# A change to a kernel

A Trainium2 kernel in raw Bass. Each change is traced through the code before it is run; then its result is given, and at the end why.

## The inputs

The reference program's inputs, by name, type and shape:

~~~text
x: float32 [3125, 256]
src: int32 [53125]
dst: int32 [53125]
edge_type_4: int32 [53125]
L0_gnn_W: float32 [256, 256]
L0_gnn_a_l: float32 [1, 4, 64]
L0_gnn_a_r: float32 [1, 4, 64]
L0_ffn_attention_mask: float32 [8, 1, 1, 256]
L0_ffn_wr: float32 [256, 1]
L0_ffn_br: float32 [1]
L0_ffn_w1: float32 [256, 1024]
L0_ffn_b1: float32 [1024]
L0_ffn_w2: float32 [1024, 256]
L0_ffn_b2: float32 [256]
L1_gnn_self_W: float32 [256, 256]
L1_gnn_self_b: float32 [256]
L1_gnn_rel_W: float32 [4, 256, 256]
L1_ffn_router_w: float32 [8, 256]
L1_ffn_w1: float32 [8, 256, 256]
L1_ffn_b1: float32 [8, 256]
L1_ffn_w2: float32 [8, 256, 256]
L1_ffn_b2: float32 [8, 256]
~~~

## The kernel

This version passes the check below. Parts that the changes do not touch are left out, as marked.

~~~python
import itertools
from contextlib import ExitStack
import concourse.bass as bass
from concourse import mybir
ALU = mybir.AluOpType
ACT = mybir.ActivationFunctionType
AX = mybir.AxisListType.X
F32 = mybir.dt.float32
F16 = mybir.dt.float16
BF16 = mybir.dt.bfloat16
I32 = mybir.dt.int32
U16 = mybir.dt.uint16
# ... lines 13 to 15 left out
E = 53125
D = 256
NP = 125
NT = N // NP
EC = E // NP
HEADS = 4
# ... lines 22 to 29 left out
PAIR = 256
PAIRS = (E + NT * (PAIR - 1)) // PAIR
COLS = 2 * PAIRS
GRP = 8
GROUPS = COLS // GRP
TILES_B = (E + NT * 127) // 128
GROUPS_B = (TILES_B + GRP - 1) // GRP
COLS_B = GROUPS_B * GRP
QUADS = GRP // 2
DEEP = 3
# ... lines 40 to 46 stand in the diff
RANK_PHASE = MARK_PHASES + TOTAL_PHASES
B_PHASE = 16
B_STEPS = 17
B_END = B_PHASE + 2 * B_STEPS
# ... lines 51 to 56 stand in the diff
AW = 260
U5 = 5
SPANS = ((0, 112), (112, NP))
# ... lines 60 to 63 left out
LOW = 2048
# ... lines 65 to 71 left out
MOE_TILES = (2 * N + EXP * 127) // 128
MOE_BODY = 14
# ... lines 74 to 83 left out
    def up(self):
        self.n += 1
        return 1
class Floor:
    def __init__(self, nc, at):
        self.nc, self.at = nc, at
    def tile(self, name, shape, dt=F32):
        size = 2 if dt in (F16, BF16, U16) else 4
        for n in shape[1:]:
            size *= n
        t = self.nc.alloc_sbuf_tensor_at(name, list(shape), dt, offset=self.at)
        self.at += (size + 31) // 32 * 32
        assert self.at <= 229344, (name, self.at)
        return t
def build(nc, x, src, dst, etype, W, a_l, a_r, wr, br, w1, b1, w2, b2,
          self_W, self_b, rel_W, router, mw1, mb1, mw2, mb2, out):
    ctx = ExitStack()
    sem = lambda name: ctx.enter_context(nc.semaphore(name))
    sems = lambda name, n: [sem(f"{name}_{k}") for k in range(n)]
    ps = ctx.enter_context(nc.psum_tensor("ps", [128, 8, 512], F32))
# ... lines 104 to 111 stand in the diff
    ident, ones, before, upto, lower, iota_n = (base.tile(n, [128, 128]) for n in ("ident", "ones", "before", "upto", "lower", "iota_n"))
    iota_c, iota_r = base.tile("iota_c", [128, COLS], F16), base.tile("iota_r", [128, 128], F16)
    zeros_e = base.tile("zeros_e", [128, NT * CHAINS + 1], F16)
    row_f = base.tile("row_f", [128, 1])
    xa = base.tile("xa", [NP, NT, D])
    acc = base.tile("acc", [NP, NT * AW])
    acc3 = acc[:, :].rearrange("p (t c) -> p t c", c=AW)
    gath = base.tile("gath", [128, RING, AW])
    hot_at = base.at
# ... lines 121 to 126 left out
    words = {"a": 1, "b": 2}
    unit, units, cols = {"a": PAIR, "b": 128}, {"a": PAIRS, "b": COLS_B}, {"a": COLS, "b": COLS_B}
    local = {g: base.tile(f"local_{g}", [128, cols[g]]) for g in "ab"}
    index = {g: base.tile(f"index_{g}", [128, cols[g]], I32) for g in "ab"}
    acc_at = {g: base.tile(f"acc_at_{g}", [1, units[g]], I32) for g in "ab"}
# ... lines 132 to 135 left out
    low = Floor(nc, base.at)
    keys = {g: low.tile(f"key_{g}", [NP, EC], I32) for g in "ab"}
# ... lines 138 to 147 left out
    plan = {g: low.tile(f"plan_{g}", [NP, 4, EC]) for g in "ab"}
    plans_at = low.at
    src_f, dst_f, typed_f, tmp_e = (low.tile(n, [NP, EC]) for n in ("src_f", "dst_f", "typed_f", "tmp_e"))
    tile_f, pos = ({g: low.tile(f"{n}_{g}", [NP, EC]) for g in "ab"} for n in ("tile_f", "pos"))
    local_f = low.tile("local_f", [NP, EC])
    key_f, oth_f = {"a": src_f, "b": dst_f}, {"a": dst_f, "b": typed_f}
    above_b, mark_b, unmark_b, ones_b = (low.tile(n, [128, 128], BF16) for n in ("above_b", "mark_b", "unmark_b", "ones_b"))
    early = {"a": Floor(nc, hot_at), "b": Floor(nc, h_at)}
    totals = {g: early[g].tile(f"totals_{g}", [1, NT, CHAINS]) for g in "ab"}
    prefix = {g: early[g].tile(f"prefix_{g}", [1, NT * CHAINS + 1]) for g in "ab"}
    bases = {g: early[g].tile(f"bases_{g}", [1, NT, CHAINS]) for g in "ab"}
    cnt, whole, shift = (low.tile(n, [1, NT]) for n in ("cnt", "whole", "shift"))
    ends = low.tile("ends", [1, 2, NT])
    end_col = low.tile("end_col", [NT, 2])
    reach = {g: early[g].tile(f"reach_{g}", [NT, units[g]]) for g in "ab"}
    plans_end = low.at
    unit_tile = low.tile("unit_tile", [1, COLS_B])
    assert early["a"].at <= hot_at + 4 * RING * NP and early["b"].at <= h_end
    in_tile = {g: m.bitcast(BF16)[:, 0:NT * EC].rearrange("p (q e) -> p q e", e=EC) for g, m in (
        ("a", acc[:, :]), ("b", xa[:, :, :].rearrange("p t d -> p (t d)")))}
# ... lines 168 to 175 stand in the diff
    hot_t = low.tile("hot_t", [NP, 2, GRP, 128], BF16)
    hle = low.tile("hle", [128, 2, GRP * HEADS])
    score = low.tile("score", [128, 2, 2, GRP * HEADS])
    expo = low.tile("expo", [128, 2, GRP * HEADS])
    mid = Floor(nc, base.at)
    wide = mid.tile("wide", [128, NT * D])
    self_s = mid.tile("self_s", [128, 2, D])
    sb_s = mid.tile("sb_s", [NP, D])
    moe_at = mid.at
# ... lines 185 to 187 left out
    mid.at = plans_at
# ... lines 189 to 199 left out
    br_s = mid.tile("br_s", [NP, 1])
    assert b1_s_at >= low.at
    junk_d = mid.tile("junk_d", [NP, D])
    digits = mid.tile("digits", [128, len(CHOICE)], I32)
    found, tried, digit = (mid.tile(n, [128, 1], I32) for n in ("found", "tried", "digit"))
    votes, chosen, positive, sign, wanted, limit = (mid.tile(n, [128, 1]) for n in ("votes", "chosen", "positive", "sign", "wanted", "limit"))
    over, level, run = (mid.tile(n, [NP, NT]) for n in ("over", "level", "run"))
    junk = hot[:, :, :].rearrange("p s n -> p (s n)").bitcast(BF16)[:, 0:N]
    dinv = mid.tile("dinv", [NP, NT, HEADS])
# ... lines 209 to 215 stand in the diff
    mw2_s = end.tile("mw2_s", [128, EXP * 2 * D])
    r_s = end.tile("r_s", [EXP, D])
# ... lines 218 to 232 left out
    at_w1, at_w2 = (end.tile(n, [1, MOE_TILES], I32) for n in ("at_w1", "at_w2"))
# ... lines 234 to 238 left out
    hot_er = gath[:, :, :].rearrange("p s c -> p (s c)")[0:NP, 0:NT * 128].bitcast(F16).rearrange("p (j r) -> p j r", r=128)
    hot_ec = wide[0:NP, 0:2 * NT * MOE_TILES].bitcast(F16).rearrange("p (k t v c) -> p k t v c", k=2, v=2, c=MOE_TILES)
    w1_flat = w1b[:, :, :].rearrange("p e n -> p (e n)")
# ... lines 242 to 248 stand in the diff
    rank_made, rank_read = sem("rank_made"), sem("rank_read")
    ends_turned, reach_ready, reach_summed = sem("ends_turned"), sem("reach_ready"), sem("reach_summed")
    planned, slots_ready, tail_spread = sem("sorts_planned"), sem("slots_ready"), sem("tail_spread")
    var_ready, root_done, norm_ready = sem("var_ready"), sem("root_done"), sem("norm_ready")
# ... lines 253 to 261 stand in the diff
    parts_ready, gm_ready = sem("hl_parts_ready"), sem("gm_ready")
    s_gath = sems("gathered", RING)
    hot_ready, hot_turned, hot_copied = sem("hot_ready"), sem("hot_turned"), sem("hot_copied")
    picked, pick_summed, scored, exp_done = sem("picked"), sem("pick_summed"), sem("scored"), sem("exp_done")
    rows_weighed = sem("rows_weighed")
    summed = {g: sem(f"pairs_summed_{g}") for g in "ab"}
    added = {g: sem(f"pairs_added_{g}") for g in "ab"}
    acc_normed, x1_made, x_added, dotted = sem("acc_normed"), sem("x1_made"), sem("x_added"), sem("dotted")
    wcol_ready, wcol_turned, wrow_ready, w_stored, wall_in = (
        sem(n) for n in ("wcol_ready", "wcol_turned", "wrow_ready", "w_stored", "wall_in"))
    up_made, gelu_done, down_made, ffn_copied, b2_added, x2_made = (
        sem(n) for n in ("up_made", "gelu_done", "down_made", "ffn_copied", "b2_added", "x2_made"))
    y_made, y_copied = sem("y_made"), sem("y_copied")
    rel_hot, self_made, self_added = sem("rel_hot"), sem("self_made"), sem("self_added")
    rs_turned, rt_copied = sem("rs_turned"), sem("rt_copied")
    third_summed, x3_made, router_centered = sem("third_summed"), sem("x3_made"), sem("router_centered")
    logit_made, logit_ready, prob_exp = (sem(n) for n in ("logit_made", "logit_ready", "prob_exp"))
    routed, route_made = sem("routed"), sem("route_made")
    er_col, er_row, er_hot, nodes_made = (sem(n) for n in ("er_col", "er_row", "er_hot", "nodes_made"))
    moe_ready = sem("moe_ready")
    turned, first_done, second_done, gelu_e, rows_in, staged, y_done = (
        sem(n) for n in ("turned", "first_done", "second_done", "gelu_e", "rows_in", "staged", "y_done"))
    y_put = sems("y_put", MOE_BODY)
    y_in, combined, out_stored = sems("y_in", SETS), sem("combined"), sem("out_stored")
    iota_p = ps[:, 3, 0:128]
# ... lines 287 to 307 left out
    def setup_pool(p):
        p.memset(ones[:, :], 1.0).then_inc(pool_step, pn.up())
        p.wait_ge(pool_step, pn.n)
        for tile, op, cm in ((ident, ALU.is_equal, -1), (before, ALU.is_gt, -1), (upto, ALU.is_ge, -1), (lower, ALU.is_gt, 1)):
            p.affine_select(tile[:, :], ones[:, :], pattern=[[-cm, 128]], compare_op=op, fill=0.0, base=0, channel_multiplier=cm)
        for tile, n in ((iota_c, COLS), (iota_r, 128), (iota_n, 128)):
            p.iota(tile[:, :], [[1, n]], base=0, channel_multiplier=0, allow_small_or_imprecise_dtypes=True)
        p.iota(row_f[:, :], [[1, 1]], base=0, channel_multiplier=1, allow_small_or_imprecise_dtypes=True)
        p.iota(away[:, :], [[1, 1]], base=0, channel_multiplier=AWAY, allow_small_or_imprecise_dtypes=True)
        p.memset(ones_b[:, :], 1.0)
        p.memset(prefix["a"][:, 0:1], 0.0)
# ... lines 319 to 324 stand in the diff
        s.dma_start(keys["b"][:, :], ev(dst)).then_inc(dst_in, 16)
        for lo, hi in SPANS:
            s.dma_start(xa[lo:hi, :, :], x_rows[lo:hi, :, :]).then_inc(x_in, 16)
        s.dma_start(type_i[:, :], ev(etype)).then_inc(typ_in, 16)
# ... lines 329 to 335 stand in the diff
            for k, a in ((0, a_r), (4, a_l)):
                s.dma_start(a_bd[(h % 2) * HD:(h % 2 + 1) * HD, h // 2, k + h:k + h + 1],
                            a[0, h, :].rearrange("(d o) -> d o", o=1)).then_inc(a_in, 16)
    plan_bank = lambda g, h: ps[:, {"a": 4, "b": 6}[g] + h, :]
    def marks_vector(v):
        v.wait_ge(pool_ready, CONSTS)
# ... lines 342 to 357 left out
    def chain_bases(v, g, n):
        v.wait_ge(totals_made, n + 1)
        for h, (lo, m) in enumerate(CHAIN_HALVES):
# ... lines 361 to 378 left out
        v.scalar_tensor_tensor(shift[:, :], shift[:, :], float(unit[g]), first[:, :, 0], ALU.mult, ALU.subtract).then_inc(vector_step, vn.up())
        v.wait_ge(vector_step, vn.n)
        v.tensor_tensor(bases[g][:, :, :], first, shift[:, :].unsqueeze(2).to_broadcast([1, NT, CHAINS]), ALU.add).then_inc(bases_ready, 1)
    def chain_totals(t, g, n, half):
        lo, m = CHAIN_HALVES[half]
# ... lines 384 to 389 left out
    def rank_step(t, g, n, i):
# ... lines 391 to 394 left out
        for h, (lo, m) in enumerate(CHAIN_HALVES):
# ... lines 396 to 401 left out
            t.matmul(bank, mark_b[0:NP, 0:NP], at(i), start=False, stop=(i == PSTEPS - 1), skip_group_check=True).then_inc(rank_made, 1)
    def read_rank(v, g, n, i):
        for h, (lo, m) in enumerate(CHAIN_HALVES):
# ... lines 405 to 407 left out
    def finish_places(v, g, n):
        v.wait_ge(rank_read, 2 * PSTEPS * (n + 1))
        row, column = plan[g][:, 0, :], plan[g][:, 1, :]
        v.tensor_scalar(column, pos[g][:, :], 1.0 / 128, -63.5 / 128, ALU.mult, ALU.add)
        v.scalar_tensor_tensor(local_f[:, :], tile_f[g][:, :], -float(NP), key_f[g][:, :], ALU.mult, ALU.add).then_inc(vector_step, vn.up())
        v.wait_ge(vector_step, vn.n)
        v.tensor_scalar(column, column, BIG, BIG, ALU.add, ALU.subtract).then_inc(vector_step, vn.up())
        v.wait_ge(vector_step, vn.n)
        v.scalar_tensor_tensor(row, column, -128.0, pos[g][:, :], ALU.mult, ALU.add).then_inc(vector_step, vn.up())
    def finish_words(v):
        low_bits, high_bits = plan["a"][:, 2, :], plan["a"][:, 3, :]
        v.tensor_scalar(high_bits.bitcast(I32), local_f[:, :], 2.0 * 2 ** 23, 4.0 * 2 ** 23, ALU.mult, ALU.add)
        v.tensor_scalar(tmp_e[:, :], oth_f["a"][:, :], float(LOW), 15.0 * LOW, ALU.is_ge, ALU.mult).then_inc(vector_step, vn.up())
# ... lines 421 to 430 stand in the diff
        v.tensor_scalar(tmp_e[:, :], oth_f["b"][:, :], 1.0 / LOW, -(LOW - 1) / 2 / LOW, ALU.mult, ALU.add).then_inc(vector_step, vn.up())
        v.wait_ge(vector_step, vn.n)
        v.tensor_scalar(tmp_e[:, :], tmp_e[:, :], BIG, BIG, ALU.add, ALU.subtract).then_inc(vector_step, vn.up())
        v.wait_ge(vector_step, vn.n)
        v.scalar_tensor_tensor(pay2, tmp_e[:, :], -float(LOW), oth_f["b"][:, :], ALU.mult, ALU.add)
        v.tensor_scalar(local_f[:, :], local_f[:, :], 1.0, None, ALU.add).then_inc(vector_step, vn.up())
# ... lines 437 to 444 stand in the diff
        t.matmul(plan_bank(g, 0)[0:NT, 0:1], ends[:, n, :], ones[0:1, 0:1], start=True, stop=True).then_inc(ends_turned, 1)
    def unit_tiles_tensor(t, g, n):
        t.wait_ge(reach_ready, n + 1)
        t.matmul(plan_bank(g, 0)[0:1, 0:units[g]], ones[0:NT, 0:1], reach[g][:, :], start=True, stop=True).then_inc(reach_summed, 1)
    def reach_vector(v, g, n):
# ... lines 450 to 452 left out
        v.tensor_scalar(reach[g][:, :], iota_c[0:NT, 0:units[g]], -MARK / unit[g], end_col[:, n:n + 1], ALU.add, ALU.is_ge).then_inc(reach_ready, 1)
    def unit_tiles_vector(v, g, n):
        v.wait_ge(reach_summed, n + 1)
        tiles = unit_tile[:, 0:units[g]]
        v.tensor_scalar(tiles, plan_bank(g, 0)[0:1, 0:units[g]], float(NT - 1), None, ALU.min).then_inc(vector_step, vn.up())
# ... lines 458 to 460 left out
        v.tensor_scalar(acc_at[g][:, :], tiles, float(AW), None, ALU.mult).then_inc(vector_step, vn.up())
# ... lines 462 to 487 left out
    def h_steps_scalar(a):
        a.wait_ge(norm_ready, 1)
        for step in range(H_SLOTS):
            t = step
            if t < NT:
                if t >= U5:
                    a.wait_ge(x_turned, t - U5 + 1)
                a.activation(xs[:, t % U5, :], flat(xa, t), ACT.Identity, bias=nmr[:, t:t + 1], scale=rstd[:, t:t + 1]).then_inc(x_normed, 1)
# ... lines 496 to 502 left out
            if t >= 0:
# ... lines 504 to 507 left out
                if t == 0:
                    a.wait_ge(pool_ready, HRL)
                a.copy(hrl[0:NP, t, :], ps[0:NP, 2 + t % 2, D:264]).then_inc(h_copied, 1)
            yield
    def h_weights_tensor(t_eng):
        t_eng.wait_ge(pool_ready, CONSTS)
# ... lines 514 to 543 left out
            yield
    def h_sync(s):
        for t in range(NT):
# ... lines 547 to 598 stand in the diff
    def close_sort(t, g):
        for k in range(words[g]):
            ins = t.matmul(ps[:, 6 + k, 0:COLS], zeros_e[0:NP, 0:128], iota_c[0:NP, :], start=False, stop=True, skip_group_check=True)
        ins.then_inc(sort_closed, 1)
    def unpack_words(v):
        word, low_i = hi_s[:, :], local["a"][:, :].bitcast(I32)
        v.wait_ge(sort_closed, 1)
        v.wait_ge(words_back, 16)
        v.tensor_tensor(word, word, ps[:, 6, 0:COLS], ALU.add).then_inc(vector_step, vn.up())
        v.wait_ge(vector_step, vn.n)
        v.tensor_scalar(index["a"][:, :], word.bitcast(I32), 20, LOW, ALU.logical_shift_right, ALU.bitwise_and)
        v.tensor_scalar(low_i, word.bitcast(I32), 13, LOW - 1, ALU.logical_shift_right, ALU.bitwise_and).then_inc(vector_step, vn.up())
        v.wait_ge(vector_step, vn.n)
        v.tensor_tensor(index["a"][:, :], index["a"][:, :], low_i, ALU.bitwise_or).then_inc(slots_ready, 1)
        v.tensor_scalar(word.bitcast(I32), word.bitcast(I32), 24, 127, ALU.logical_shift_right, ALU.bitwise_and).then_inc(vector_step, vn.up())
        v.wait_ge(vector_step, vn.n)
        v.tensor_scalar(local["a"][:, :], word.bitcast(I32), -2.0, None, ALU.add).then_inc(vector_step, vn.up())
# ... lines 616 to 627 left out
    def sort_a_pool(p):
        p.wait_ge(words_ready, 1)
        p.wait_ge(slots_cleared, 64)
        for c in range(SENT):
            if c >= RING:
                p.wait_ge(s_gath[c % RING], 16 * (c // RING))
            p.indirect_dma_start(slot_tab, bass.IndirectOffsetOnAxis(ap=sent_to[:, c:c + 1], axis=0),
                                 sent_word[:, c:c + 1], None).then_inc(s_gath[c % RING], 16)
    def send_words(p, lo, hi):
        if lo == 0:
            p.wait_ge(words_ready, 2)
        for c in range(lo, hi):
            slot = c % RING
            p.wait_ge(s_gath[slot], 16 * (sent_by(slot) + groups_in(slot) + c // RING))
            p.indirect_dma_start(slot_tab_b, bass.IndirectOffsetOnAxis(ap=sent_to_b[:, c:c + 1], axis=0),
                                 sent_word_b[:, c:c + 1], None).then_inc(s_gath[slot], 16)
# ... lines 644 to 650 stand in the diff
        v.wait_ge(vector_step, vn.n)
        v.tensor_tensor(index["b"][:, :], index["b"][:, :], high_b[:, :], ALU.bitwise_or)
        v.tensor_scalar(hi_b[:, :], hi_b[:, :], 0, 127, ALU.logical_shift_right, ALU.bitwise_and).then_inc(vector_step, vn.up())
        v.wait_ge(vector_step, vn.n)
        v.tensor_scalar(high_b[:, :].bitcast(F32), hi_b[:, :], 0.0, None, ALU.add).then_inc(vector_step, vn.up())
# ... lines 656 to 662 stand in the diff
    def left_scores(v):
        parts = hl_parts[:, :].rearrange("p (t h c) -> p t h c", t=NT, h=HEADS)
# ... lines 665 to 676 left out
    def front_vector(v):
# ... lines 678 to 697 left out
        v.wait_ge(vector_step, vn.n)
        norm_sums(v, ALL)
# ... lines 700 to 707 stand in the diff
                unit_tiles_vector(v, "a", 0)
            if i == A_STEPS - 2:
                left_scores(v)
        unpack_words(v)
    def front_scalar(a):
        a.wait_ge(pool_ready, CONSTS)
        h_weights_scalar(a)
        norm_root(a, 1, ALL)
        a.wait_ge(planned, 1)
# ... lines 717 to 723 stand in the diff
        for half in range(2):
            chain_totals(t, "a", 0, half)
# ... lines 726 to 729 left out
        t.wait_ge(planned, 1)
        open_sort(t, "a")
# ... lines 732 to 738 stand in the diff
        close_sort(t, "a")
    def plan_b_vector(v, k):
        if k < MARK_PHASES:
            per = -(-NT // MARK_PHASES)
            if k == 0:
                v.wait_ge(typ_in, 16)
                v.tensor_copy(tmp_e[:, :], type_i[:, :]).then_inc(vector_step, vn.up())
                v.wait_ge(vector_step, vn.n)
                yield
                v.scalar_tensor_tensor(typed_f[:, :], tmp_e[:, :], float(N), src_f[:, :], ALU.mult, ALU.add)
                v.memset(prefix["b"][:, 0:1], 0.0)
                tile_numbers(v, "b")
                v.wait_ge(x_normed, NT)
                yield
            for q in range(k * per, min(NT, (k + 1) * per)):
                mark_tiles(v, "b", q, q + 1)
                yield
        elif k == RANK_PHASE:
            for _ in range(3):
                yield
            chain_bases(v, "b", 1)
# ... lines 760 to 771 left out
    def plan_b_tensor(t, k, late):
# ... lines 773 to 782 left out
        if k == B_PHASE and not late:
            t.wait_ge(planned, 2)
            open_sort(t, "b")
    def gather_group(p, k, table, width, g):
        per = GRP * 128 // unit[g]
        if k == TAIL:
            p.wait_ge(tail_spread, words[g])
# ... lines 790 to 797 left out
    def attention_pool(p):
        p.wait_ge(gm_ready, 1)
        p.partition_all_reduce(gmax[:, :], gm[:, :], 128, RMAX).then_inc(pool_ready, 1)
# ... lines 801 to 805 left out
    def spread_tail(v, g):
        at = slice(GRP * TAIL, cols[g])
        rows = {"a": hi_s.bitcast(I32), "b": high_b}[g][:, 0:cols[g] - GRP * TAIL]
        v.tensor_scalar(rows, local[g][:, at], 0.0, away[:, 0:1], ALU.is_lt, ALU.mult).then_inc(vector_step, vn.up())
        v.wait_ge(vector_step, vn.n)
        v.tensor_tensor(index[g][:, at], index[g][:, at], rows, ALU.add).then_inc(tail_spread, 1)
    def one_hots(v, k, g, ready):
        if k >= DEEP:
            v.wait_ge(summed[g], GRP * 128 // unit[g] * (k - DEEP + 1))
        at = local[g][:, k * GRP:(k + 1) * GRP]
        v.tensor_tensor(hot[:, ring(k):ring(k) + GRP, :], iota_p[:, 0:NP].unsqueeze(1).to_broadcast([128, GRP, NP]),
                        at.unsqueeze(2).to_broadcast([128, GRP, NP]), ALU.is_equal).then_inc(ready, 1)
# ... lines 818 to 821 left out
        at = acc[:, bass.ds(offset, width)]
# ... lines 823 to 832 left out
    def attention_vector(v):
        hr_max = gmax[:, :].unsqueeze(1).to_broadcast([128, GRP, HEADS])
        v.wait_ge(slots_ready, 1)
        v.wait_ge(pool_ready, GMAX)
        v.tensor_copy(iota_p, iota_n[:, :]).then_inc(vector_step, vn.up())
        v.wait_ge(vector_step, vn.n)
        for k in range(2):
            one_hots(v, k, "a", hot_ready)
        v.memset(acc[:, :], 0.0).then_inc(vector_step, vn.up())
# ... lines 842 to 848 stand in the diff
            v.wait_ge(pick_summed, k + 1)
            v.tensor_tensor(rows3(score[:, g, 1, :]), rows3(hle[:, g, :]), hr_max, ALU.add)
# ... lines 851 to 853 left out
            next(steps, None)
# ... lines 855 to 865 left out
            for half in range(2):
                rows = gath[:, lo + 4 * half:lo + 4 * half + 4, 0:D].rearrange("p s (h d) -> p s h d", h=HEADS)
                by = weight_p(g)[:, 4 * half:4 * half + 4, :]
                v.tensor_tensor(rows, rows, by.unsqueeze(3).to_broadcast([128, 4, HEADS, HD]), ALU.mult).then_inc(rows_weighed, 1)
# ... lines 870 to 889 left out
    def attention_scalar(a):
        for k in range(2):
            copy_hots(a, k)
        for k in range(GROUPS):
            lo = ring(k)
            a.wait_ge(scored, k + 1)
# ... lines 896 to 902 stand in the diff
    def turn_hots(t, k):
        t.wait_ge(hot_ready, k + 1)
# ... lines 905 to 910 left out
    def attention_tensor(t):
# ... lines 912 to 915 left out
        for k in range(-1, GROUPS):
# ... lines 917 to 930 left out
            for half in range(2):
# ... lines 932 to 934 left out
                if half == 0:
                    plan_b_tensor(t, k, 1)
# ... lines 937 to 943 stand in the diff
    def ffn_sync(s):
        bcast = lambda row, k: row.rearrange("(o d) -> o d", o=1).to_broadcast([k, row.shape[0]])
# ... lines 946 to 948 left out
        phase = iter(range(B_PHASE + 2, GROUPS, 2))
        beside = lambda: s.wait_ge(added["a"], QUADS * next(phase) + 2)
        for i in range(SETS):
            beside()
            for lo, hi in SPANS:
                s.dma_start(xa[lo:hi, set_of(i), :], x_rows[lo:hi, set_of(i), :]).then_inc(x_in, 16)
# ... lines 955 to 987 left out
    def choose_vector(v):
# ... lines 989 to 991 left out
        for r, (_, low_bit) in enumerate(CHOICE):
# ... lines 993 to 996 left out
        v.tensor_scalar(run[:, :], w_col[:, :], 0.0, None, ALU.is_ge, ALU.add, accum_out=votes[0:NP, :]).then_inc(wcol_ready, 1)
        v.wait_ge(wcol_turned, 1)
        v.tensor_scalar(positive[:, :], ps[:, 7, 0:1], TOPK - 0.5, None, ALU.is_ge).then_inc(vector_step, vn.up())
# ... lines 1000 to 1007 left out
        for r, (bits, low_bit) in enumerate(CHOICE):
            v.tensor_tensor(tried[:, :], digits[:, r:r + 1], found[:, :], ALU.bitwise_or).then_inc(vector_step, vn.up())
            step()
            v.tensor_scalar(junk, w_all[:, :], tried[:, :].bitcast(F32), None, ALU.is_ge, ALU.add, accum_out=votes[:, :]).then_inc(vector_step, vn.up())
            step()
            v.tensor_scalar(chosen[:, :], votes[:, :], wanted[:, 0:1], None, ALU.is_ge).then_inc(wcol_ready, 1)
            v.wait_ge(wcol_turned, 3 + r)
            v.tensor_scalar(digit[:, :], ps[:, 7, 256 + r:257 + r], -1.0, float(2 ** low_bit), ALU.add, ALU.mult).then_inc(vector_step, vn.up())
# ... lines 1016 to 1021 left out
        v.tensor_scalar(level[:, :], w_col[:, :], limit[0:NP, 0:1], None, ALU.is_equal).then_inc(vector_step, vn.up())
# ... lines 1023 to 1049 left out
    def ffn_vector(v):
# ... lines 1051 to 1056 left out
        def divide(i):
            rows = acc3[:, set_of(i), 0:D].rearrange("p t (h d) -> p t h d", h=HEADS)
            v.tensor_tensor(rows, rows, dinv[:, set_of(i), :].unsqueeze(3).to_broadcast([NP, U5, HEADS, HD]), ALU.mult).then_inc(acc_normed, 1)
# ... lines 1060 to 1124 left out
    def ffn_scalar(a):
# ... lines 1126 to 1130 left out
        for step in range(U5 + 2):
            t = step
            if t < U5:
                a.activation(acc_cols(t, D), flat(xa, t), ACT.Identity, bias=nmr[:, t:t + 1], scale=rstd[:, t:t + 1]).then_inc(x_normed, 1)
# ... lines 1135 to 1138 left out
        for i in range(SETS):
            for c in range(HC):
                for half, (lo, n) in enumerate(SPLIT):
                    m = 16 * i + 2 * c + half
                    a.wait_ge(up_made, m + 1)
                    a.activation(hid[:, c, lo:lo + n], ps[:, m % 4, 0:n], ACT.Gelu_apprx_tanh, bias=b1_s[:, c:c + 1]).then_inc(gelu_done, 1)
# ... lines 1145 to 1187 left out
                choose_tensor(t_eng, (i, "up", c))
# ... lines 1189 to 1211 left out
    def table_pool(p):
        p.wait_ge(norm_ready, 5)
        p.memset(acc[:, :], 0.0).then_inc(pool_ready, 1)
        p.memset(gath[:, :, D:AW], 1.0).then_inc(pool_ready, 1)
# ... lines 1216 to 1250 left out
    def table_sync(s):
        y_rows = y_tab.rearrange("(r n) d -> n r d", r=REL)
        for t in range(NT):
            s.wait_ge(y_copied, t + 1)
            for lo, hi in SPANS:
                s.dma_start(y_rows[t * NP + lo:t * NP + hi, :, :], ybuf[lo:hi, t % U5, :, :]).then_inc(rows_stored[t % U5], 16)
# ... lines 1257 to 1285 left out
    def relation_vector(v):
        v.wait_ge(slots_ready, 3)
        v.wait_ge(pool_ready, ONES1)
        v.wait_ge(rel_in, 16 * 6)
        v.wait_ge(y_copied, NT)
        v.tensor_copy(iota_p, iota_n[:, :]).then_inc(vector_step, vn.up())
# ... lines 1292 to 1304 left out
    def relation_scalar(a):
        a.wait_ge(norm_ready, 5)
        for i in range(NT):
            a.wait_ge(x_turned, TURN["self"] + i)
            a.activation(xs[:, 0, :], flat(xa, i), ACT.Identity, bias=nmr[:, i:i + 1], scale=rstd[:, i:i + 1]).then_inc(x_normed, 1)
# ... lines 1310 to 1316 left out
    def relation_tensor(t):
        t.wait_ge(pool_ready, ONES1)
# ... lines 1319 to 1345 left out
    def route_pool(p):
        p.iota(order[:, :, :], [[0, NT], [-1, EXP]], base=EXP, channel_multiplier=0, allow_small_or_imprecise_dtypes=True)
        p.iota(dump[:, :], [[128, MOE_TILES]], base=2 * (N + NP + 1), channel_multiplier=1, allow_small_or_imprecise_dtypes=True)
        p.iota(row_id[:, :], [[1, 1]], base=1, channel_multiplier=1, allow_small_or_imprecise_dtypes=True).then_inc(pool_ready, 1)
    def route_scalar(a):
# ... lines 1351 to 1358 left out
        for t in range(NT):
            a.activation(acc_cols(t, D), flat(xa, t), ACT.Identity, bias=nmr[:, t:t + 1], scale=rstd[:, t:t + 1]).then_inc(x_normed, 1)
        for k in range(2):
            a.wait_ge(er_col, k + 1)
            a.mul(hot_ec[:, k, :, 0, :], hot_ec[:, k, :, 1, :], row_id[:, 0:1]).then_inc(er_row, 1)
# ... lines 1364 to 1400 left out
    def route_sync(s):
        for t in range(NT):
            s.wait_ge(x_normed, TURN["moe"] + t + 1)
            for lo, hi in SPANS:
                s.dma_start(xn_tab[t * NP + lo:t * NP + hi, :], acc[lo:hi, t * AW:t * AW + D]).then_inc(rows_stored[t % U5], 16)
    def route_vector(v):
        v.wait_ge(added["b"], COLS_B)
# ... lines 1408 to 1426 left out
        v.wait_ge(pool_ready, IOTAS)
        v.wait_ge(logit_made, NT)
        for k, (left, most) in enumerate(((logit_p, s1), (comb[:, :, :], s2))):
# ... lines 1430 to 1433 left out
            v.tensor_tensor(top[:, :, :], left, b8(most), ALU.is_equal).then_inc(vector_step, vn.up())
# ... lines 1435 to 1439 left out
            v.tensor_tensor(top[:, :, :], top[:, :, :], b8(s2), ALU.is_equal).then_inc(vector_step, vn.up())
# ... lines 1441 to 1460 left out
        v.tensor_scalar(reach_e[:, :], iota_c[0:EXP, 0:MOE_TILES], tot_e[:, 2:3], None, ALU.is_ge).then_inc(routed, 1)
# ... lines 1462 to 1481 left out
        for k in range(2):
            v.tensor_tensor(hot_ec[:, k, :, 1, :], iota_r[0:NP, 0:MOE_TILES].unsqueeze(1).to_broadcast([NP, NT, MOE_TILES]),
                            spread(slot_col[:, k, :], MOE_TILES), ALU.is_equal).then_inc(er_col, 1)
# ... lines 1485 to 1491 left out
        v.tensor_scalar(tile_e[:, :], ps[0:1, 4, 0:MOE_TILES], float(EXP - 1), None, ALU.min).then_inc(vector_step, vn.up())
# ... lines 1493 to 1496 left out
        tiles, rows = ps[:, 6, MOE_TILES:2 * MOE_TILES], ps[:, 6, 0:MOE_TILES]
# ... lines 1498 to 1502 left out
        v.tensor_tensor(place_f[:, :], rows, held[:, :], ALU.mult).then_inc(vector_step, vn.up())
# ... lines 1504 to 1507 left out
        v.scalar_tensor_tensor(node_f[:, :], node_f[:, :], float(NP), place_f[:, :], ALU.mult, ALU.add).then_inc(vector_step, vn.up())
        v.wait_ge(vector_step, vn.n)
        v.tensor_scalar(away_e[:, :], node_f[:, :], 0.0, away[:, 0:1], ALU.is_equal, ALU.mult).then_inc(vector_step, vn.up())
# ... lines 1511 to 1602 left out
        at = {}
# ... lines 1604 to 1621 left out
    def moe_scalar(a):
        a.wait_ge(moe_ready, 1)
        a.wait_ge(moe_in, MOE_IN)
        for u in range(MOE_TILES):
# ... lines 1626 to 1630 left out
            for c in range(2):
                ins = a.activation(hid_e[:, u % 2, c, :], ps[:, 2 + u % 2, c * 128:(c + 1) * 128], ACT.Gelu,
                                   bias=w1_flat[:, bass.ds(b_at[u % MOE_BODY] + 3 * D + c, 1)])
# ... lines 1634 to 1670 left out
    with ctx, nc.Block() as block:
        @block.sync
        def _(s):
# ... lines 1674 to 1682 left out
        def _(p):
# ... lines 1684 to 1692 left out
        def _(v):
# ... lines 1694 to 1703 left out
        def _(a):
# ... lines 1705 to 1713 left out
        def _(t):
# ... lines 1715 to 1739 left out
~~~

## The check

Each version is built for the chip and then run in the instruction-level simulator with its race detector on. The run must end, and the outputs must be finite and agree with the reference within bounds. A version can fail by a data race, a semaphore race, a deadlock, NaN or inf, wrong values, a read of memory that it has not written, or a refusal by the build. The simulator fills memory that was never written with NaN and refuses most reads of bytes that still belong to an earlier tile. The race detector takes semaphore waits and drains, with what follows from them, as order. Queue order serves between TensorE's matmuls and transposes, except in the row-tile case below; on another engine it does not order a compute instruction's write after an earlier compute instruction's read, whatever the distance. It also counts as data races, when nothing orders them, two engines on one PSUM bank and 32-partition quadrant, reads included; two matmuls from different row tiles of one tiling mode into one bank and quadrant; and two Pool instructions in which different Q7 cores both read or both write the same 16 partitions, the cores being counted from each operand's start partition. A wait on an engine's compute instruction covers its earlier compute instructions. Most reads of SBUF or PSUM bytes last written under another tensor's name are refused, padding included.

## Change 1, to the kernel above

~~~diff
--- before.py
+++ after.py
@@ -40,7 +40,7 @@
 RING = DEEP * GRP
 SORT_N = 17
 SORT_STEPS = EC // SORT_N
-A_STEPS = 19
+A_STEPS = 18
 SENT = EC - A_STEPS * SORT_N
 MARK_PHASES = 3
 TOTAL_PHASES = 2
@@ -51,6 +51,7 @@
 SENT_B = EC - B_STEPS * SORT_N
 SEND_FIRST, SEND_NORMED, SEND_FFN = 16, 1, 3
 CHUNKS = ((0, 9), (9, 17))
+LIT = (3, 2)
 TAIL = E // 128 // GRP
 AWAY = 23
 LOAD = 4
@@ -104,8 +105,8 @@
     h_tab = nc.dram_tensor("h_tab", [N, AW], F32, kind="Internal").ap()
     y_tab = nc.dram_tensor("y_tab", [REL * N, D], F32, kind="Internal").ap()
     w_tab = nc.dram_tensor("w_tab", [N], F32, kind="Internal").ap()
-    slot_tab = nc.dram_tensor("slot_tab", [128 * COLS, 1], F32, kind="Internal").ap()
-    slot_tab_b = nc.dram_tensor("slot_tab_b", [128 * COLS_B, 1], I32, kind="Internal").ap()
+    slot_tab = nc.dram_tensor("slot_tab", [128 * (COLS + SENT), 1], F32, kind="Internal").ap()
+    slot_tab_b = nc.dram_tensor("slot_tab_b", [128 * (COLS_B + SENT_B), 1], I32, kind="Internal").ap()
     xn_tab = nc.dram_tensor("xn_tab", [N, D], F32, kind="Internal").ap()
     y_nodes = nc.dram_tensor("y_nodes", [2 * N + MOE_TILES * 128, D], F32, kind="Internal").ap()
     base = Floor(nc, 16512)
@@ -168,8 +169,10 @@
     hot_c = low.tile("hot_c", [NP, SORT_N, COLS], F16)
     hot_r = low.tile("hot_r", [NP, SORT_N, 128], F16)
     bits_a = low.tile("bits_a", [NP, EC], U16)
-    sent_word = low.tile("sent_word", [NP, SENT])
-    sent_to = low.tile("sent_to", [NP, SENT], I32)
+    sent_word = low.tile("sent_word", [128, SENT])
+    sent_to = low.tile("sent_to", [128, SENT], I32)
+    apart = hot_r[:, :, :].rearrange("p s c -> p (s c)")[:, 0:LIT[0] * COLS].rearrange("p (s c) -> p s c", c=COLS)
+    turned_bits = tmp_e
     hot_of = {"a": hot_c[:, :, :].rearrange("p s c -> p (s c)").bitcast(BF16).rearrange("p (s c) -> p s c", c=COLS), "b": hot_c[:, :, :]}
     hi_s = low.tile("hi_s", [128, COLS])
     pay = low.tile("pay", [NP, 2, SORT_N, 128], F16)
@@ -209,7 +212,8 @@
     xn_t = wide[:, 0:2 * N].rearrange("p (k n) -> p k n", k=2)
     xb = wide[0:NP, :].rearrange("p (t d) -> p t d", d=D)
     ybuf = Floor(nc, ybuf_at).tile("ybuf", [NP, U5, REL, D])
-    sent_word_b, sent_to_b = (mid.tile(n, [NP, SENT_B], I32) for n in ("sent_word_b", "sent_to_b"))
+    sent_word_b, sent_to_b = (mid.tile(n, [128, SENT_B], I32) for n in ("sent_word_b", "sent_to_b"))
+    assert mid.at - 4 * 2 * 128 >= low.at
     hi_b, high_b = (mid.tile(n, [128, COLS_B], I32) for n in ("hi_b", "high_b"))
     end = Floor(nc, moe_at)
     w1b = end.tile("w1b", [128, EXP, W1B])
@@ -242,7 +246,7 @@
     vector_step, scalar_step, pool_step = sem("vector_step"), sem("scalar_step"), sem("pool_step")
     vn, an, pn = Steps(), Steps(), Steps()
     pool_ready = sem("pool_ready")
-    CONSTS, ABD, HRL, GMAX, ACC1, ONES1, IOTAS = range(1, 8)
+    CONSTS, ABD, HRL, SENDS, GMAX, ACC1, ONES1, IOTAS = range(1, 9)
     src_in, dst_in, typ_in, w_in, a_in, x_in = (sem(n) for n in ("src_in", "dst_in", "typ_in", "w_in", "a_in", "x_in"))
     ffn_in, rel_in, moe_in = sem("ffn_in"), sem("rel_in"), sem("moe_in")
     tiles_marked, totals_made, bases_ready = sem("tiles_marked"), sem("totals_made"), sem("bases_ready")
@@ -253,9 +257,9 @@
     w_turned_p, w_turned_a, wa_made, wa_copied = (sem(n) for n in ("w_turned_p", "w_turned_a", "wa_made", "wa_copied"))
     x_normed, x_turned, xt_copied = sem("x_normed"), sem("x_turned"), sem("xt_copied")
     h_made, h_copied, rows_stored = sem("h_made"), sem("h_copied"), sems("rows_stored", U5)
-    rows_hot = {g: sem(f"rows_hot_{g}") for g in "ab"}
+    rows_hot, cols_lit = sem("rows_hot"), sem("cols_lit")
     cols_hot = {g: sem(f"cols_hot_{g}") for g in "ab"}
-    weighed = {g: sem(f"payloads_weighed_{g}") for g in "ab"}
+    weighed = sem("payloads_weighed")
     moved = {g: sem(f"columns_moved_{g}") for g in "ab"}
     sort_closed = sem("sort_closed")
     slots_cleared, words_ready, words_back = (sem(n) for n in ("slots_cleared", "words_ready", "words_back"))
@@ -319,6 +323,10 @@
         p.memset(zeros_e[:, :], 0.0).then_inc(pool_ready, 1)
         p.memset(a_bd[:, :, :], 0.0).then_inc(pool_ready, 1)
         p.memset(hrl[:, :, :], -3.0e38).then_inc(pool_ready, 1)
+        for word, to, columns, n in ((sent_word, sent_to, COLS, SENT), (sent_word_b, sent_to_b, COLS_B, SENT_B)):
+            p.memset(word[:, :], 0)
+            ins = p.iota(to[:, :], [[128, n]], base=128 * columns, channel_multiplier=1)
+        ins.then_inc(pool_ready, 1)
     def setup_sync(s):
         ev = lambda v: v.rearrange("(p c) -> p c", c=EC)
         s.dma_start(keys["a"][:, :], ev(src)).then_inc(src_in, 16)
@@ -329,7 +337,7 @@
         s.dma_start(w_cat[:, :, 0:D], matrix(W)).then_inc(w_in, 16)
         s.wait_ge(pool_ready, ABD)
         for table, n, dt in ((slot_tab, COLS, F32), (slot_tab_b, COLS_B, I32)):
-            slots = table.rearrange("(p c) o -> p (c o)", c=n)
+            slots = table[0:128 * n, :].rearrange("(p c) o -> p (c o)", c=n)
             for half in range(2):
                 s.dma_start(slots[:, half * (n // 2):(half + 1) * (n // 2)], zeros_e[:, 0:n].bitcast(dt)).then_inc(slots_cleared, 16)
         for h in range(HEADS):
@@ -421,10 +429,12 @@
         v.wait_ge(vector_step, vn.n)
         v.scalar_tensor_tensor(bits_a[:, :], oth_f["a"][:, :], 15.0 * 1024, tmp_e[:, :], ALU.add, ALU.add).then_inc(vector_step, vn.up())
         v.wait_ge(vector_step, vn.n)
+        v.tensor_scalar(turned_bits[:, :], high_bits, -1.0, None, ALU.mult)
         v.tensor_copy(low_bits, bits_a[:, :].bitcast(F16)).then_inc(planned, 1)
+        v.wait_ge(pool_ready, SENDS)
         v.wait_ge(planned, 1)
-        v.tensor_tensor(sent_word[:, :], low_bits[:, EC - SENT:], high_bits[:, EC - SENT:], ALU.mult)
-        v.scalar_tensor_tensor(sent_to[:, :], plan["a"][:, 0, EC - SENT:], float(COLS), plan["a"][:, 1, EC - SENT:], ALU.mult, ALU.add
+        v.tensor_tensor(sent_word[0:NP, :], low_bits[:, EC - SENT:], high_bits[:, EC - SENT:], ALU.mult)
+        v.scalar_tensor_tensor(sent_to[0:NP, :], plan["a"][:, 0, EC - SENT:], float(COLS), plan["a"][:, 1, EC - SENT:], ALU.mult, ALU.add
                                ).then_inc(words_ready, 1)
     def finish_pays(v):
         pay1, pay2 = plan["b"][:, 2, :], plan["b"][:, 3, :]
@@ -437,8 +447,8 @@
         v.wait_ge(vector_step, vn.n)
         v.scalar_tensor_tensor(pay1, tmp_e[:, :], 128.0, local_f[:, :], ALU.mult, ALU.add).then_inc(planned, 1)
     def finish_sent(v):
-        v.scalar_tensor_tensor(sent_word_b[:, :], oth_f["b"][:, EC - SENT_B:], 128.0, local_f[:, EC - SENT_B:], ALU.mult, ALU.add)
-        v.scalar_tensor_tensor(sent_to_b[:, :], plan["b"][:, 0, EC - SENT_B:], float(COLS_B), plan["b"][:, 1, EC - SENT_B:], ALU.mult, ALU.add
+        v.scalar_tensor_tensor(sent_word_b[0:NP, :], oth_f["b"][:, EC - SENT_B:], 128.0, local_f[:, EC - SENT_B:], ALU.mult, ALU.add)
+        v.scalar_tensor_tensor(sent_to_b[0:NP, :], plan["b"][:, 0, EC - SENT_B:], float(COLS_B), plan["b"][:, 1, EC - SENT_B:], ALU.mult, ALU.add
                                ).then_inc(words_ready, 1)
     def turn_ends(t, g, n):
         t.wait_ge(rank_read, 2 * PSTEPS * (n + 1))
@@ -547,52 +557,82 @@
             s.wait_ge(h_copied, t + 1)
             for lo, hi in SPANS:
                 s.dma_start(h_tab[t * NP + lo:t * NP + hi, :], hbuf[lo:hi, t % U5, :]).then_inc(rows_stored[t % U5], 16)
-    def rows_hot_step(v, g, i, c):
+    def lit(c):
+        return range(CHUNKS[c][1] - LIT[c], CHUNKS[c][1])
+    def own(c):
+        return CHUNKS[c][1] - CHUNKS[c][0] - LIT[c] + 1
+    def edges_vector(v, i, c):
+        lo, hi = CHUNKS[c]
+        if i:
+            v.wait_ge(moved["a"], 2 * (i - 1) + c + 1)
+        for j in range(lo, hi):
+            at = i * SORT_N + j
+            ins = v.tensor_scalar(pay[:, 0, j, :], iota_r[0:NP, :], plan["a"][:, 0, at:at + 1], plan["a"][:, 2, at:at + 1],
+                                  ALU.is_equal, ALU.mult)
+            if j not in lit(c):
+                v.tensor_scalar(hot_of["a"][:, j, :], iota_c[0:NP, :], plan["a"][:, 1, at:at + 1], plan["a"][:, 3, at:at + 1],
+                                ALU.is_equal, ALU.mult).then_inc(cols_hot["a"], 1)
+        ins.then_inc(cols_hot["a"], 1)
+    def edges_scalar(a, i, c):
+        if i:
+            a.wait_ge(moved["a"], 2 * (i - 1) + c + 1)
+        for n, j in enumerate(lit(c)):
+            at = i * SORT_N + j
+            ins = a.activation(apart[:, n, :], iota_c[0:NP, :], ACT.Abs, bias=plan["a"][:, 1, at:at + 1], scale=-1.0)
+        ins.then_inc(scalar_step, an.up())
+        a.wait_ge(scalar_step, an.n)
+        for n, j in enumerate(lit(c)):
+            at = i * SORT_N + j
+            ins = a.activation(hot_of["a"][:, j, :], apart[:, n, :], ACT.Relu, bias=plan["a"][:, 3, at:at + 1],
+                               scale=turned_bits[:, at:at + 1]).then_inc(cols_lit, 1)
+    def edges_tensor(t, i, c):
+        lo, hi = CHUNKS[c]
+        ahead = i * (own(0) + own(1)) + c * own(0)
+        lit_ahead = i * sum(LIT) + c * LIT[0]
+        for j in range(lo, hi):
+            if j in lit(c):
+                t.wait_ge(cols_hot["a"], ahead + own(c))
+                t.wait_ge(cols_lit, lit_ahead + j - lit(c)[0] + 1)
+            else:
+                t.wait_ge(cols_hot["a"], ahead + j - lo + 1)
+            ins = t.matmul(ps[:, 6, 0:COLS], pay[:, 0, j, :], hot_of["a"][:, j, :], start=False, stop=False, skip_group_check=True)
+        ins.then_inc(moved["a"], 1)
+    def rows_hot_step(v, i, c):
         lo, hi = CHUNKS[c]
         n = hi - lo
         if i:
-            v.wait_ge(weighed[g], 2 * (i - 1) + c + 1)
+            v.wait_ge(weighed, 2 * (i - 1) + c + 1)
         at = i * SORT_N + lo
-        numbers = iota_r[0:NP, :] if g == "a" else iota_p[0:NP, :]
-        v.tensor_tensor(hot_r[:, lo:hi, :], numbers.unsqueeze(1).to_broadcast([NP, n, 128]),
-                        plan[g][:, 0, at:at + n].unsqueeze(2).to_broadcast([NP, n, 128]), ALU.is_equal).then_inc(rows_hot[g], 1)
-    def col_hot_step(v, g, i, c, j):
+        v.tensor_tensor(hot_r[:, lo:hi, :], iota_p[0:NP, :].unsqueeze(1).to_broadcast([NP, n, 128]),
+                        plan["b"][:, 0, at:at + n].unsqueeze(2).to_broadcast([NP, n, 128]), ALU.is_equal).then_inc(rows_hot, 1)
+    def hot_steps(v, i, c):
         lo, hi = CHUNKS[c]
-        if j == lo and i:
-            v.wait_ge(moved[g], 2 * (i - 1) + c + 1)
-        at = i * SORT_N + j
-        if g == "a":
-            ins = v.tensor_scalar(hot_of[g][:, j, 0:cols[g]], iota_c[0:NP, 0:cols[g]], plan[g][:, 1, at:at + 1], plan[g][:, 3, at:at + 1],
-                                  ALU.is_equal, ALU.mult)
-        else:
-            ins = v.tensor_scalar(hot_of[g][:, j, 0:cols[g]], iota_c[0:NP, 0:cols[g]], plan[g][:, 1, at:at + 1], None, ALU.is_equal)
-        if g == "a" or j == hi - 1:
-            ins.then_inc(cols_hot[g], 1)
-    def hot_steps(v, g, i, c):
-        rows_hot_step(v, g, i, c)
+        rows_hot_step(v, i, c)
         yield
-        for j in range(*CHUNKS[c]):
-            col_hot_step(v, g, i, c, j)
+        for j in range(lo, hi):
+            if j == lo and i:
+                v.wait_ge(moved["b"], 2 * (i - 1) + c + 1)
+            at = i * SORT_N + j
+            ins = v.tensor_scalar(hot_of["b"][:, j, 0:COLS_B], iota_c[0:NP, 0:COLS_B], plan["b"][:, 1, at:at + 1], None, ALU.is_equal)
+            if j == hi - 1:
+                ins.then_inc(cols_hot["b"], 1)
             yield
-    def weigh_step(a, g, i, c):
-        a.wait_ge(rows_hot[g], 2 * i + c + 1)
+    def weigh_step(a, i, c):
+        a.wait_ge(rows_hot, 2 * i + c + 1)
         if i:
-            a.wait_ge(moved[g], 2 * (i - 1) + c + 1)
+            a.wait_ge(moved["b"], 2 * (i - 1) + c + 1)
         for j in range(*CHUNKS[c]):
             at = i * SORT_N + j
-            for k in range(words[g]):
-                ins = a.mul(pay[:, k, j, :], hot_r[:, j, :], plan[g][:, 2 + k, at:at + 1])
-        ins.then_inc(weighed[g], 1)
-    def move_step(t, g, i, c):
-        if g == "b":
-            t.wait_ge(cols_hot[g], 2 * i + c + 1)
-        t.wait_ge(weighed[g], 2 * i + c + 1)
+            for k in range(words["b"]):
+                ins = a.mul(pay[:, k, j, :], hot_r[:, j, :], plan["b"][:, 2 + k, at:at + 1])
+        ins.then_inc(weighed, 1)
+    def move_step(t, i, c):
+        t.wait_ge(cols_hot["b"], 2 * i + c + 1)
+        t.wait_ge(weighed, 2 * i + c + 1)
         for j in range(*CHUNKS[c]):
-            if g == "a":
-                t.wait_ge(cols_hot[g], i * SORT_N + j + 1)
-            for k in range(words[g]):
-                ins = t.matmul(ps[:, 6 + k, 0:cols[g]], pay[:, k, j, :], hot_of[g][:, j, 0:cols[g]], start=False, stop=False, skip_group_check=True)
-        ins.then_inc(moved[g], 1)
+            for k in range(words["b"]):
+                ins = t.matmul(ps[:, 6 + k, 0:COLS_B], pay[:, k, j, :], hot_of["b"][:, j, 0:COLS_B], start=False, stop=False, skip_group_check=True)
+        ins.then_inc(moved["b"], 1)
     def open_sort(t, g):
         for k in range(words[g]):
             t.matmul(ps[:, 6 + k, 0:COLS], zeros_e[0:NP, 0:128], iota_c[0:NP, :], start=True, stop=False, skip_group_check=True)
@@ -644,7 +684,7 @@
     def words_b_sync(s):
         for u in range(RING):
             s.wait_ge(s_gath[u], 16 * (sent_by(u) + groups_in(u) + sent_b_by(u)))
-        s.dma_start(hi_b[:, :], slot_tab_b.rearrange("(p c) o -> p (c o)", c=COLS_B)).then_inc(words_back, 16)
+        s.dma_start(hi_b[:, :], slot_tab_b[0:128 * COLS_B, :].rearrange("(p c) o -> p (c o)", c=COLS_B)).then_inc(words_back, 16)
     def merge_words(v):
         v.wait_ge(words_back, 32)
         v.tensor_scalar(high_b[:, :], hi_b[:, :], 7, 2 ** 14 - 1, ALU.logical_shift_right, ALU.bitwise_and).then_inc(vector_step, vn.up())
@@ -656,7 +696,7 @@
         v.wait_ge(vector_step, vn.n)
         v.tensor_tensor(local["b"][:, :], local["b"][:, :], high_b[:, :].bitcast(F32), ALU.add).then_inc(slots_ready, 1)
     def words_sync(s):
-        rows = slot_tab.rearrange("(p c) o -> p (c o)", c=COLS)
+        rows = slot_tab[0:128 * COLS, :].rearrange("(p c) o -> p (c o)", c=COLS)
         for u in range(RING):
             s.wait_ge(s_gath[u], 16 * sent_by(u))
         s.dma_start(hi_s[:, :], rows).then_inc(words_back, 16)
@@ -700,8 +740,7 @@
         norm_scale(v, 1, ALL)
         for i in range(A_STEPS):
             for c in range(2):
-                for _ in hot_steps(v, "a", i, c):
-                    pass
+                edges_vector(v, i, c)
             if i == 0:
                 reach_vector(v, "a", 0)
             if i == 1:
@@ -717,7 +756,7 @@
         steps = h_steps_scalar(a)
         for i in range(A_STEPS):
             for c in range(2):
-                weigh_step(a, "a", i, c)
+                edges_scalar(a, i, c)
                 next(steps, None)
     def front_tensor(t):
         t.wait_ge(pool_ready, CONSTS)
@@ -732,7 +771,7 @@
         steps = h_steps_tensor(t)
         for i in range(A_STEPS):
             for c in range(2):
-                move_step(t, "a", i, c)
+                edges_tensor(t, i, c)
                 next(steps, None)
             if i == 0:
                 unit_tiles_tensor(t, "a", 0)
@@ -842,7 +881,7 @@
         for k in range(GROUPS):
             g, lo = k % 2, ring(k)
             moving = k - B_PHASE
-            steps = plan_b_vector(v, k) if moving < 0 else hot_steps(v, "b", moving // 2, moving % 2) if k < B_END else iter(())
+            steps = plan_b_vector(v, k) if moving < 0 else hot_steps(v, moving // 2, moving % 2) if k < B_END else iter(())
             v.wait_ge(picked, k + 1)
             v.tensor_reduce(hle[:, g, :], ps[:, 2, 0:GRP * 12].rearrange("p (s c) -> p s c", c=3), AX, ALU.add).then_inc(pick_summed, 1)
             next(steps, None)
@@ -896,7 +935,7 @@
             a.activation(gath[:, lo:lo + GRP, D:AW], rows3(expo[:, k % 2, :]), ACT.Exp)
             a.activation(weight_p(k % 2), rows3(expo[:, k % 2, :]), ACT.Exp).then_inc(exp_done, 1)
             if B_PHASE <= k < B_END:
-                weigh_step(a, "b", (k - B_PHASE) // 2, (k - B_PHASE) % 2)
+                weigh_step(a, (k - B_PHASE) // 2, (k - B_PHASE) % 2)
             if k + 2 < GROUPS:
                 a.wait_ge(picked, k + 1)
                 copy_hots(a, k + 2)
@@ -937,7 +976,7 @@
                     if k + 2 < GROUPS:
                         turn_hots(t, k + 2)
             if B_PHASE <= k < B_END:
-                move_step(t, "b", (k - B_PHASE) // 2, (k - B_PHASE) % 2)
+                move_step(t, (k - B_PHASE) // 2, (k - B_PHASE) % 2)
             if k == B_END - 1:
                 close_sort(t, "b")
     FFN_IN = 16 * 12
~~~

### Trace

1. The diff in order.
   - `A_STEPS` goes 19→18, so `SENT = 425 - 18*17 = 119`. `LIT = (3, 2)` is added.
   - `slot_tab` and `slot_tab_b` get 128*SENT and 128*SENT_B more rows.
   - `sent_word`, `sent_to` and the two b tiles go from NP to 128 partitions. `apart` is a view of `hot_r`, `turned_bits` is `tmp_e`, and an assert on `mid.at` is added.
   - `pool_ready` gets `SENDS` = 4. `rows_hot` and `weighed` become single semaphores, and `cols_lit` is new.
   - `setup_pool` fills the four sent tiles. `setup_sync` clears only the first 128*n rows.
   - `finish_words` writes `turned_bits` and waits for `SENDS`. Sent writes are limited to `0:NP`.
   - Sort a gets `edges_vector`, `edges_scalar` and `edges_tensor` (pay, hot_c, apart, bank 6). The old step functions become b-only.
   - Readbacks slice the tables, and callers are renamed.

2. Does the `pool_ready` numbering match? Printed increments: `zeros_e` 1, `a_bd` 2, `hrl` 3, last iota 4. `partition_all_reduce` then gives GMAX = 5, and the rest shift by one by name. The last iota covers the earlier memsets and iota. Consistent.

3. Are the spare rows 125..127 legal? For column c and partition p, `sent_to` holds 128*COLS + 128*c + p. For a the maximum is 128*464 + 128*118 + 127 = 128*(464+119) - 1, the last row of the table. Targets are unique within each DMA, as the Trainium skill's DMA page requires of a scatter. Those rows are never read back, since both readbacks slice `0:128*COLS` or `0:128*COLS_B`. Vector overwrites rows 0..124 after `v.wait_ge(pool_ready, SENDS)`, and Pool reads after `words_ready`. That chain is closed.

4. Space. SENT grows by 17 words: each a tile goes from 416 to 480 bytes, 128 in all. The assert uses 4*2*128 = 1024 bytes, while the b tiles take 2*544 = 1088; it is 64 bytes slack. The mid tiles that fix `mid.at` are left out, so nothing follows from the printed lines about an overlap.

5. `turned_bits` on `tmp_e`: is it written while still read, or overwritten early? The last reader, `bits_a`, increments `vector_step`, and a wait precedes the new write. `tensor_copy(low_bits...)` with `planned` comes after it, and `front_scalar` waits `planned` ≥ 1. The next printed writer is `plan_b_vector` at k = 0, after `unpack_words` waited `sort_closed`. That follows the last matmuls, which waited for every `cols_lit`. Ordered.

6. Values of the Abs/Relu pair. Abs gives |col - c|, an integer 0..463, exact in F16. Relu computes high - d*high: d = 0 gives high, d = 1 gives 0, larger d gives a negative number, so 0. For local = 124, high is 2^125 and d ≥ 9 sends the affine to -inf before Relu. A Relu of -inf is 0, although the skill pages do not print its special results. The bf16 output of a power of two is exact. Abs and Relu are among the filler functions the skill's ScalarE page puts in every table set.

7. Semaphore counts for `cols_hot["a"]`. Chunk 0 has j = 0..8 with lit 6, 7, 8: six increments plus one on the last pay, and `own(0)` = 9-0-3+1 = 7. Chunk 1 has j = 9..16 with lit 15, 16: six plus one, and `own(1)` = 8-2+1 = 7. At i = 17, c = 1, ahead = 17*14+7 = 245 and the last wait is 252 = 18*14. `cols_lit` at i = 17, c = 1: 85+3 = 88, waits 89 and 90 = 18*5. All reachable, no deadlock there.

8. Reuse of `pay` and `hot_c`. Trip (i, c) waits `moved["a"]` ≥ 2(i-1)+c+1. `moved` rises once per chunk, so (1,0) waits 1, (9,1) waits 18 and (17,1) waits 34. Each j belongs to one chunk, so the matmuls that read it last are exactly those covered. Vector and Scalar write different j of `hot_of["a"]`. Closed.

9. Reuse of `apart`. `LIT[0]*COLS` = 1392 elements, within 17*128 = 2176. The write is `apart[:, n, :]` with n from `enumerate(lit(c))`: chunk 0 uses slots 0, 1, 2 and chunk 1 uses slots 0, 1. Unlike `hot_c`, the slots are therefore shared by neighbouring chunks. Abs to Relu inside a chunk is ordered by `a.wait_ge(scalar_step, an.n)`. What orders the next chunk's Abs write after this chunk's Relu read?
   - (0,0): Abs writes slots 0..2, wait, three Relus read them and increment `cols_lit` to 3.
   - (0,1): `if i:` is false, so there is no wait; Abs writes slots 0 and 1, which Relus of (0,0) read.
   - (1,0): waits `moved["a"]` ≥ 1, which proves only chunk (0,0); Relus of (0,1) read slots 0 and 1 just before.
   - (9,0): waits 17, chunk (8,0); the latest readers are in (8,1), chunk number 18.
   The `moved` wait always reaches two chunks back, one short. The `scalar_step` wait stands after the Abs, so it comes too late.

10. Could `next(steps, None)` between chunks supply the order? Step 0 of `h_steps_scalar` waits `norm_ready`, a Vector event unrelated to the Relu, then issues `x_normed`. Waiting for a Tensor reply to that very activation in the same step would be needed, and lines 496 to 502 are left out. The printed wait, `x_turned` ≥ t - U5 + 1, lies five steps back. Normalising covers only NT = 25 steps (N = 3125 is consistent with COLS = 464 divisible by 8), while there are 36 chunks. So the last chunks have no new normalisation whose reply could order a Relu, and once the generator ends they run back to back. `edges_scalar(17, 1)` waits 34, chunk (16,1), while Relus of (17,0) have read slots 0 and 1.

11. Does ScalarE's FIFO serve? The check states that queue order on an engine other than TensorE does not order a write after an earlier read. The same engine therefore needs a wait on the Relu's completion, and the printed chain has none.

12. Remaining: the b functions keep their former waits with g fixed, and vector's first `hot_r` write for b follows `sort_closed`. Clear.

13. Weighing. Spare rows, counts, values and `turned_bits` hold. The write-after-read on `apart`, slots 0 and 1, between each chunk's Relu and the next chunk's Abs on ScalarE is present on every schedule, at the latest in the chunks after the normalising steps end. The forecast is that the race detector reports a data race on the `hot_r` bytes.

Verdict before the run: it fails with a data race (chance of passing: 9 in 100).

### Result

The version produced NaN or inf.

~~~text
NonfiniteError: dt.float16@hot_r_122_set:[[2176, 125], [1, 464]]_scaled_and_biased has 2128 nonfinite elements, 3.6689655172413795%
~~~

## Trying a fix

The message names the operand of a ScalarE activation after scale and bias, read from `hot_r`, whose bytes `apart` views: 125 partitions of 464 elements, 2128 of 58000 nonfinite, which is 3.669 percent. Step 6 saw the -inf but excused it, because Relu returns 0; the check refuses the intermediate. `finish_words` makes high 2^(2*local - 123), so locals 122, 123 and 124 overflow from distances 129, 33 and 9. The line at fault is the Relu with `scale=turned_bits`. A repair must form the 0/1 column from finite values and multiply by high afterwards; shifting the exponents cannot suffice, since they already span 248 binades. Step 9's reuse of `apart` also needs a wait on the preceding readers, which `cols_lit` counts.

~~~diff
--- before.py
+++ after.py
@@ -173,5 +173,4 @@
     sent_to = low.tile("sent_to", [128, SENT], I32)
     apart = hot_r[:, :, :].rearrange("p s c -> p (s c)")[:, 0:LIT[0] * COLS].rearrange("p (s c) -> p s c", c=COLS)
-    turned_bits = tmp_e
     hot_of = {"a": hot_c[:, :, :].rearrange("p s c -> p (s c)").bitcast(BF16).rearrange("p (s c) -> p s c", c=COLS), "b": hot_c[:, :, :]}
     hi_s = low.tile("hi_s", [128, COLS])
@@ -430,5 +429,4 @@
         v.scalar_tensor_tensor(bits_a[:, :], oth_f["a"][:, :], 15.0 * 1024, tmp_e[:, :], ALU.add, ALU.add).then_inc(vector_step, vn.up())
         v.wait_ge(vector_step, vn.n)
-        v.tensor_scalar(turned_bits[:, :], high_bits, -1.0, None, ALU.mult)
         v.tensor_copy(low_bits, bits_a[:, :].bitcast(F16)).then_inc(planned, 1)
         v.wait_ge(pool_ready, SENDS)
@@ -575,4 +573,6 @@
         ins.then_inc(cols_hot["a"], 1)
     def edges_scalar(a, i, c):
+        if i or c:
+            a.wait_ge(cols_lit, i * sum(LIT) + c * LIT[0])
         if i:
             a.wait_ge(moved["a"], 2 * (i - 1) + c + 1)
@@ -583,7 +583,10 @@
         a.wait_ge(scalar_step, an.n)
         for n, j in enumerate(lit(c)):
+            ins = a.activation(apart[:, n, :], apart[:, n, :], ACT.Relu, bias=ones[0:NP, 0:1], scale=-1.0)
+        ins.then_inc(scalar_step, an.up())
+        a.wait_ge(scalar_step, an.n)
+        for n, j in enumerate(lit(c)):
             at = i * SORT_N + j
-            ins = a.activation(hot_of["a"][:, j, :], apart[:, n, :], ACT.Relu, bias=plan["a"][:, 3, at:at + 1],
-                               scale=turned_bits[:, at:at + 1]).then_inc(cols_lit, 1)
+            a.mul(hot_of["a"][:, j, :], apart[:, n, :], plan["a"][:, 3, at:at + 1]).then_inc(cols_lit, 1)
     def edges_tensor(t, i, c):
         lo, hi = CHUNKS[c]
~~~

Relu(1 - distance) stays between -462 and 1 before clamping, and its 0 or 1 times high is finite and exact in bf16. `ones` precedes `CONSTS`. The next Abs waits for 3 columns after chunk 0 and 5 after each trip, all issued earlier on ScalarE, so no deadlock follows. `cols_lit` still ends at 90. The main remaining risk is a fault in left-out placement, such as the early Pool fills of the b tiles, that the first error hid. Chance of passing: 80 in 100.

The patched version passed the check.

The run confirms that the finite 0/1 column, multiplied by high afterwards, passes; the patched version was not run on a chip. This cures the overflow and keeps the five lit columns of a trip on ScalarE. It costs a third ScalarE instruction per lit column, a second `scalar_step` wait per chunk and, in every chunk but the first, a `cols_lit` wait, which holds the next Abs until the last chunk's products are done. The "must" of the repair is too strong: a distance capped at 1 before the affine would keep high − d·high finite as well (not run). No run tested that `cols_lit` wait alone, so its need is not proven.

## Why change 1 failed

The check decides: a version fails by NaN or inf, and the message shows that the operand after scale and bias is inspected too. Before the change Vector's `is_equal` and `mult` gave 0 or high, so nothing overflowed. No run shows harm on a chip: by the Trainium skill's ScalarE page a ±Inf after the affine gives a constant of the function, and if Relu's constant for −Inf is 0, the result would be right (not run).

The trace in hindsight. Step 6 went wrong. It derived the -inf before Relu, then closed the point with "A Relu of -inf is 0", as if only the stored result counted. Any lit edge at local 124 brings such elements, since a row of 464 columns always holds distances of 9 or more. Step 13's "values" among the things that "hold" repeats the error.

Steps 9 to 11 put a race on `apart` first, and step 13 forecast that report, which did not come: the run stopped at the inf. From the printed lines the race remains a possible second fault, as step 10's left-out waits may cover only part of the loop. Step 10 asks too much where it calls for a Tensor reply "to that very activation": any Tensor signal sent after that chunk's `edges_tensor` would order its Relus, since `edges_tensor` has waited for `cols_lit`. Step 13's "on every schedule" is not shown either, because those waits and `H_SLOTS` are not printed. The patched version adds the `cols_lit` wait for it, so its pass does not show whether the detector would have reported the race.

To carry over. When an activation's scale and bias are data, as in Relu(bias − d·bias), work out the affine at the largest bias and the largest distance and compare it with the fp32 limit before the function is applied. An inf that the function would clamp still fails a check that inspects the affine.
